# A change to a kernel

A Trainium2 kernel in Tile for eight cores. Each change is traced through the code before it is run; then its result is given, and at the end why.

## The inputs

From the reference program:

~~~python
kernel_name = 'mk_seq_preln_d1_jaxref_r8_a9350a'
~~~

The reference program's inputs, by name, type and shape, before any split over the cores:

~~~text
L0_attn_x: bfloat16 [1, 2048, 128]
L0_attn_Wq: bfloat16 [128, 1024]
L0_attn_bq: bfloat16 [1024]
L0_attn_Wk: bfloat16 [128, 1024]
L0_attn_bk: bfloat16 [1024]
L0_attn_Wv: bfloat16 [128, 1024]
L0_attn_bv: bfloat16 [1024]
L0_attn_Wo: bfloat16 [1024, 128]
L0_attn_bo: bfloat16 [128]
L0_ffn_gate_w: bfloat16 [128, 8]
L0_ffn_w1: bfloat16 [8, 128, 512]
L0_ffn_b1: bfloat16 [8, 512]
L0_ffn_w2: bfloat16 [8, 512, 128]
L0_ffn_b2: bfloat16 [8, 128]
~~~

## The kernel

This version passes the check below.

~~~python
import math
import ml_dtypes
import numpy as np
from concourse import mybir
import concourse.bass as bass
ACT = mybir.ActivationFunctionType
OP = mybir.AluOpType
BF = mybir.dt.bfloat16
F32 = mybir.dt.float32
U32 = mybir.dt.uint32
ENG = mybir.EngineType
GROUPS = [list(range(8))]
ALL = ("core_a", "core_b", "hbm")
def input_shard_spec():
    return {
        "L0_attn_x": (None, ALL, None),
        "L0_ffn_w1": (ALL, None, None),
        "L0_ffn_b1": (ALL, None),
    }
def _tables():
    a = np.arange(2048, dtype=np.float64) * (math.pi / 4096.0)
    cos, tan = np.cos(a), np.tan(a)
    col = np.zeros((8, 128, 6), np.float32)
    row = np.zeros((8, 128, 512), ml_dtypes.bfloat16)
    for r in range(8):
        for t in range(2):
            s = slice(r * 256 + t * 128, r * 256 + t * 128 + 128)
            col[r, :, t] = cos[s]
            col[r, :, 2 + t] = tan[s]
            col[r, :, 4 + t] = 1e-6 / cos[s]
            ratio = 1.0 + tan[s][:, None] * tan[s][None, :]
            row[r, :, 256 + 128 * t:384 + 128 * t] = np.triu(ratio).astype(ml_dtypes.bfloat16)
        row[r, :, 0:256] = tan[r * 256:r * 256 + 256].astype(ml_dtypes.bfloat16)[None, :]
    eye = np.eye(128, dtype=np.float32)
    fold = np.zeros((128, 256), np.float32)
    fold[:, 0:128] = eye - 1.0 / 128.0
    fold[0, 128:256] = 1.0 / 128.0
    return col, row, eye.astype(ml_dtypes.bfloat16), fold.astype(ml_dtypes.bfloat16), eye
def kernel(tc, ins, outs):
    nc = tc.nc
    out = outs[0]
    col_np, row_np, id_np, fold_np, eye_np = _tables()
    col_d = nc.inline_tensor(col_np, name="tab_col")
    row_d = nc.inline_tensor(row_np, name="tab_row")
    id_d = nc.inline_tensor(id_np, name="tab_id")
    fold_d = nc.inline_tensor(fold_np, name="tab_fold")
    eye_d = nc.inline_tensor(eye_np, name="tab_eye")
    order = {ENG.PE, ENG.Activation, ENG.DVE, ENG.Pool, ENG.SP}
    with tc.sbuf_pool(name="sb", bufs=1) as sb, tc.sbuf_pool(name="rot", bufs=4) as rot, \
            tc.psum_pool(name="ps", bufs=1) as psp, tc.manual_schedule(engines=order):
        A0, A1, B0, B1, C0, C1, W0, W1 = range(8)
        gen = [0]
        def bank(b, dtype=F32, shape=None):
            gen[0] += 1
            shape = shape or [128, 1024 if dtype == BF else 512]
            return psp.tile(shape, dtype, name=f"ps{gen[0]}", offset=2048 * b)
        def tl(shape, dtype, name):
            return sb.tile(shape, dtype, name=name)
        def mm(o, lhsT, rhs, start):
            return nc.tensor.matmul(o, lhsT=lhsT, rhs=rhs, start=start, stop=True, skip_group_check=True)
        rc = tl([128, 8, 130], BF, "rc")
        pr_sb = tl([128, 8, 130], BF, "pr_sb")
        w1a = tl([128, 8, 512], BF, "w1a")
        every = [tl([64, 8, 2, 128], BF, f"every{t}") for t in range(2)]
        bkv = tl([128, 512], BF, "bkv")
        nc.gpsimd.memset(bkv[:].bitcast(U32), 0)
        wz = tl([128, 512], BF, "wz")
        nc.vector.memset(wz[:].bitcast(U32), 0)
        mhalf = tl([128, 1], F32, "mhalf")
        nc.vector.memset(mhalf[:], -0.5)
        vcs = [tl([128, 16, 130], BF, f"vcs{t}") for t in range(2)]
        for t in range(2):
            nc.vector.memset(vcs[t][:, :, 64:65], 1.0)
        bp = tl([128, 768], BF, "bp")
        nc.gpsimd.memset(bp[:].bitcast(U32), 0)
        bqp, b1p, b2p = bp[:, 0:128], bp[:, 128:640], bp[:, 640:768]
        pf = tl([128, 8, 130], BF, "pf")
        nc.gpsimd.memset(pf[:, 0, :].bitcast(U32), 0)
        combT = [tl([128, 128], BF, f"combT{t}") for t in range(2)]
        for t in range(2):
            nc.gpsimd.memset(combT[t][:].bitcast(U32), 0)
        def load(eng, shape, dtype, name, src, dst=None):
            t = tl(shape, dtype, name) if dst is None else None
            eng.dma_start(out=t[:] if dst is None else dst, in_=src)
            return t
        x_sb = load(nc.sync, [128, 2, 128], BF, "x_sb", ins["L0_attn_x"][0].rearrange("(t p) d -> p t d", p=128))
        wk = load(nc.scalar, [128, 1024], BF, "wk", ins["L0_attn_Wk"][:, :])
        ident = load(nc.sync, [128, 128], BF, "ident", id_d[:, :])
        load(nc.sync, None, None, None, ins["L0_attn_bk"].ap().rearrange("(a b) -> a b", a=2), bkv[0:2, :])
        wv = load(nc.sync, [128, 1024], BF, "wv", ins["L0_attn_Wv"][:, :])
        pid = nc.scalar.partition_id()
        col = load(nc.scalar, [128, 6], F32, "col", col_d[bass.ds(pid, 1), :, :].squeeze(0))
        bvb = load(nc.sync, [128, 1024], BF, "bvb", ins["L0_attn_bv"][:].unsqueeze(0).broadcast_to((128, 1024)))
        wq = load(nc.sync, [128, 1024], BF, "wq", ins["L0_attn_Wq"][:, :])
        load(nc.sync, None, None, None, ins["L0_attn_bq"].ap().rearrange("(a b) -> a b", a=8), bqp[0:8, :])
        w1o = load(nc.sync, [128, 512], BF, "w1o", ins["L0_ffn_w1"][0])
        load(nc.sync, None, None, None, ins["L0_ffn_b1"][:, :], b1p[0:1, :])
        fold = load(nc.sync, [128, 256], BF, "fold", fold_d[:, :])
        bob = load(nc.sync, [128, 128], BF, "bob", ins["L0_attn_bo"][:].unsqueeze(0).broadcast_to((128, 128)))
        gwb = load(nc.sync, [128, 8], BF, "gwb", ins["L0_ffn_gate_w"][:, :])
        eye = load(nc.sync, [128, 128], F32, "eye", eye_d[:, :])
        load(nc.sync, None, None, None, ins["L0_ffn_b2"][:, :], b2p[0:8, :])
        wo = load(nc.sync, [128, 8, 128], BF, "wo", ins["L0_attn_Wo"].ap().rearrange("(p c) d -> p c d", c=8))
        w2 = tl([128, 8, 4, 128], BF, "w2")
        def load_w2(q):
            s = slice(4 * q, 4 * q + 4)
            nc.sync.dma_start(out=w2[:, s, :, :], in_=ins["L0_ffn_w2"][s].rearrange("e (p c) d -> p e c d", c=4))
        warm = tl([128, 1], F32, "warm")
        nc.scalar.activation(warm[:], mhalf[:], ACT.Gelu)
        row = load(nc.scalar, [128, 512], BF, "row", row_d[bass.ds(pid, 1), :, :].squeeze(0))
        def sel(r, n=128):
            return ident[:, r:r + 1].broadcast_to((128, n))
        dummy = bank(C1)
        for i in range(8):
            mm(dummy[:], wz[:, 0:128], wz[:], True)
        def keep_warm(b, n):
            d = bank(b)
            for i in range(n):
                mm(d[:, 0:256], wz[:, 0:128], wz[:, 0:256], True)
        cc_ctx = tc.collective(replica_groups=GROUPS, sems=5,
                               shared_outs=[rc[:], pr_sb[:], w1a[:], every[0][:], every[1][:]])
        with cc_ctx as cc:
            sem_rc, sem_pr, sem_w1, sem_o0, sem_o1 = cc.sems
            xn = tl([128, 2, 128], BF, "xn")
            xnT = tl([128, 256], BF, "xnT")
            stt = tl([128, 2, 2, 6], F32, "stt")
            mv = tl([128, 2, 2, 2], F32, "mv")
            rs = tl([128, 2, 2], F32, "rs")
            def ln_stats(src, k, t):
                nc.vector.bn_stats(out=stt[:, k, t, :], in_=src)
                nc.vector.bn_aggr(out=mv[:, k, t, :], in_=stt[:, k, t, :])
                nc.vector.tensor_scalar(out=rs[:, k, t:t + 1], in0=mv[:, k, t, 1:2], scalar1=1e-5, scalar2=None, op0=OP.add)
                nc.gpsimd.tensor_tensor(out=rs[:, k, t:t + 1], in0=rs[:, k, t:t + 1], in1=mhalf[:], op=OP.pow)
            def ln_apply(dst, src, k, t):
                nc.vector.tensor_scalar(out=dst, in0=src, scalar1=mv[:, k, t, 0:1], scalar2=rs[:, k, t:t + 1],
                                        op0=OP.subtract, op1=OP.mult)
            for t in range(2):
                ln_stats(x_sb[:, t, :], 0, t)
            kvp = {}
            kvb = {(0, 0, 0): A0, (0, 0, 1): A1, (0, 1, 0): B0, (0, 1, 1): B1,
                   (1, 0, 0): C0, (1, 0, 1): C1, (1, 1, 0): W0, (1, 1, 1): W1}
            def kv_bias(t, kv, h):
                kvp[t, kv, h] = bank(kvb[t, kv, h])
                if kv == 0:
                    mm(kvp[t, kv, h][:], sel(h), bkv[:], True)
            kp = [tl([128, 1024], BF, f"kp{t}") for t in range(2)]
            def vcopy(o, i):
                nc.vector.tensor_copy(out=o, in_=i)
            def kv_mm(t, kv, h):
                ps = kvp[t, kv, h]
                s = slice(512 * h, 512 * h + 512)
                mm(ps[:], xnT[:, 128 * t:128 * t + 128], (wk, wv)[kv][:, s], kv == 1)
                if kv == 0:
                    nc.scalar.activation(kp[t][:, s], ps[:], ACT.Relu, scale=col[:, t:t + 1])
                else:
                    nc.vector.tensor_tensor(out=vcs[t][:, 8 * h:8 * h + 8, 0:64], in0=ps[:].rearrange("p (h d) -> p h d", d=64),
                                            in1=bvb[:, s].rearrange("p (h d) -> p h d", d=64), op=OP.add)
            def v_tan(t, hs=slice(0, 16)):
                nc.vector.tensor_scalar(out=vcs[t][:, hs, 65:130], in0=vcs[t][:, hs, 0:65], scalar1=col[:, 2 + t:3 + t],
                                        scalar2=None, op0=OP.mult)
            def x_tr(t):
                xt = bank((W0, W1)[t], BF)
                nc.tensor.transpose(xt[:, 0:128], xn[:, t, :], ident[:])
                (nc.scalar.copy if t else vcopy)(xnT[:, 128 * t:128 * t + 128], xt[:, 0:128])
            ln_apply(xn[:, 0, :], x_sb[:, 0, :], 0, 0)
            x_tr(0)
            kv_bias(0, 0, 0)
            ln_apply(xn[:, 1, :], x_sb[:, 1, :], 0, 1)
            kv_bias(0, 1, 0)
            kv_mm(0, 1, 0)
            x_tr(1)
            kv_mm(0, 0, 0)
            for t, kv, h in ((0, 1, 1), (0, 0, 1), (1, 1, 0), (1, 0, 0), (1, 1, 1), (1, 0, 1)):
                kv_bias(t, kv, h)
                kv_mm(t, kv, h)
            for h in (0, 8):
                nc.gpsimd.tensor_tensor(out=vcs[0][:, h:h + 8, 65:130], in0=vcs[0][:, h:h + 8, 0:65],
                                        in1=col[:, 2:3].unsqueeze(2).broadcast_to((128, 8, 65)), op=OP.mult)
            v_tan(1, slice(0, 8))
            v_tan(1, slice(8, 16))
            qT = tl([128, 8, 256], BF, "qT")
            qt = tl([128, 8, 256], BF, "qt")
            kT = [tl([128, 8, 128], BF, f"kT{t}") for t in range(2)]
            def q_mm(g, ps):
                for i in range(2):
                    pr = 2 * g + i
                    mm(ps[:, 256 * i:256 * i + 256], bqp, sel(pr, 256), i == 0)
                for i in range(2):
                    pr = 2 * g + i
                    mm(ps[:, 256 * i:256 * i + 256], wq[:, 128 * pr:128 * pr + 128], xnT[:], False)
            def q_act(g, ps):
                s = slice(2 * g, 2 * g + 2)
                nc.scalar.activation(qT[:, s, :], ps[:].rearrange("p (a b) -> p a b", a=2), ACT.Relu)
            def q_tan(eng, g):
                s = slice(2 * g, 2 * g + 2)
                eng.tensor_tensor(out=qt[:, s, :], in0=qT[:, s, :],
                                        in1=row[:, 0:256].unsqueeze(1).broadcast_to((128, 2, 256)), op=OP.mult)
            def k_tr(t, ps):
                for pr in range(8):
                    nc.tensor.transpose(ps[:, 128 * pr:128 * pr + 128], kp[t][:, 128 * pr:128 * pr + 128], ident[:])
            def k_copy(t, ps):
                nc.vector.tensor_copy(out=kT[t][:], in_=ps[:].rearrange("p (a b) -> p a b", a=8))
            st_all = tl([128, 8, 130], BF, "st_all")
            st_0 = tl([128, 8, 130], BF, "st_0")
            def st_mm(t, g, ps, first):
                for i, pr in enumerate(range(2 * g, 2 * g + 2)):
                    for par in range(2):
                        h = 2 * pr + par
                        mm(ps[64 * par:64 * par + 64, i * 130:i * 130 + 130], kp[t][:, 64 * h:64 * h + 64],
                           vcs[t][:, h, :], first and i == 0)
            def st_copy(dst, g, ps, copy):
                copy(dst[:, 2 * g:2 * g + 2, :], ps[:, 0:260].rearrange("p (a f) -> p a f", f=130))
            sbank = [bank(B0), bank(B1), bank(W0), bank(W1)]
            qb = [bank(A0), bank(A1)]
            for t, gs in ((0, (0, 1)), (None, ()), (1, (0, 1)), (0, (2, 3)), (1, (2, 3))):
                for g in gs:
                    st_mm(t, g, sbank[g], t == 0)
                if t == 1:
                    for g in gs:
                        st_copy(st_all, g, sbank[g], nc.scalar.copy if g % 2 else vcopy)
                if t is None:
                    for g in range(2):
                        q_mm(g, qb[g])
                        q_act(g, qb[g])
            inc_rc = cc.remote_dma_broadcast_einops(rc[:], st_all[:], remote_sem=sem_rc, rearrange="R p S f -> S p R f")
            cc.wait_inc(sem_rc, inc_rc, acquire=[rc[:]])
            nc.vector.memset(w2[0:1, 0:4, 0, 0:1], 0.0)
            load_w2(0)
            ktb = bank(C0, BF)
            k_tr(0, ktb)
            k_copy(0, ktb)
            q_tan(nc.gpsimd, 0)
            q_tan(nc.gpsimd, 1)
            qb += [bank(C1), bank(A0)]
            for g in (2, 3):
                q_mm(g, qb[g])
                q_act(g, qb[g])
            q_tan(nc.vector, 2)
            q_tan(nc.gpsimd, 3)
            w1f = tl([128, 512], BF, "w1f")
            o_t = [None, None]
            o_8 = None
            def o_slot(t, pr, par):
                if pr < 7:
                    return o_t[t][:, par, 65 * pr:65 * pr + 65]
                return o_8[:, par, 65 * t:65 * t + 65]
            row_mask = [row[:, 256 + 128 * t:384 + 128 * t] for t in range(2)]
            sms = {}
            def sc_mm(t, quad, ps):
                for i in range(4):
                    pr = 4 * quad + i
                    for par in range(2):
                        r = slice(64 * par, 64 * par + 64)
                        mm(ps[par][:, 128 * i:128 * i + 128], kT[t][r, pr, :], qT[r, pr, 128 * t:128 * t + 128], True)
            raws = {}
            def sc_raw(t, quad, ps, pars=(0, 1)):
                for par in pars:
                    raw = raws[t, quad, par] = rot.tile([128, 4, 128], BF, name="sraw")
                    nc.scalar.copy(raw[:], ps[par][:].rearrange("p (a b) -> p a b", a=4))
            def sc_mul(t, quad, pool=(), pars=(0, 1)):
                for par in pars:
                    sm = sms[t, quad, par] = rot.tile([128, 4, 128], BF, name="smask")
                    (nc.gpsimd if par in pool else nc.vector).tensor_tensor(
                        out=sm[:], in0=raws[t, quad, par][:], in1=row_mask[t].unsqueeze(1).broadcast_to((128, 4, 128)),
                        op=OP.mult)
            def sc_mask(t, quad, ps, pool=(), pars=(0, 1)):
                for par in pars:
                    sc_raw(t, quad, ps, (par,))
                    sc_mul(t, quad, pool, (par,))
            started = set()
            def first(t, pr, par):
                key = (t if pr < 7 else 2, par)
                if key in started:
                    return False
                started.add(key)
                return True
            def intra(t, prs):
                for pr in prs:
                    quad, i = divmod(pr, 4)
                    for par in range(2):
                        mm(o_slot(t, pr, par), sms[t, quad, par][:, i, :], vcs[t][:, 2 * pr + par, 0:65],
                           first(t, pr, par))
            def inter(t, st, prs):
                ts = slice(128 * t, 128 * t + 128)
                for pr in prs:
                    for qq, f in ((qT, 0), (qt, 65)):
                        for par in range(2):
                            r = slice(64 * par, 64 * par + 64)
                            mm(o_slot(t, pr, par), qq[r, pr, ts], st[r, pr, f:f + 65], first(t, pr, par))
            sc0 = [bank(W0), bank(W1)]
            sc_mm(0, 0, sc0)
            sc_raw(0, 0, sc0)
            sc1 = [bank(B0), bank(B1)]
            sc_mm(0, 1, sc1)
            nc.vector.tensor_tensor(out=rc[:, 1:6:2, :], in0=rc[:, 0:5:2, :], in1=rc[:, 1:6:2, :], op=OP.add)
            nc.vector.tensor_tensor(out=pf[:, 3:5, :], in0=rc[:, 1:2, :].broadcast_to((128, 2, 130)), in1=rc[:, 2:4, :], op=OP.add)
            nc.vector.tensor_tensor(out=rc[:, 6, :], in0=rc[:, 5, :], in1=rc[:, 6, :], op=OP.add)
            nc.vector.tensor_copy(out=pf[:, 1:3, :], in_=rc[:, 0:2, :])
            nc.vector.tensor_tensor(out=pf[:, 5:8, :], in0=pf[:, 4:5, :].broadcast_to((128, 3, 130)), in1=rc[:, 4:7, :], op=OP.add)
            nc.vector.memset(w2[0:1, 4:8, 0, 0:1], 0.0)
            load_w2(1)
            inc_pr = cc.remote_dma_broadcast_einops(pr_sb[:], pf[:], remote_sem=sem_pr, rearrange="R p S f -> S p R f")
            cc.wait_inc(sem_pr, inc_pr, acquire=[pr_sb[:]])
            sc_raw(0, 1, sc1)
            sc_mul(0, 0)
            sc_mul(0, 1)
            fb = bank(C1)
            mm(fb[:], fold[:, 0:128], w1o[:], True)
            mm(fb[:], fold[:, 128:256], b1p, False)
            nc.scalar.copy(w1f[:], fb[:])
            inc_w1 = cc.remote_dma_broadcast_einops(w1a[:], w1f[:], remote_sem=sem_w1, repeat="R p f -> S p R f")
            cc.wait_inc(sem_w1, inc_w1, acquire=[w1a[:]])
            ktb = bank(W0, BF)
            k_tr(1, ktb)
            keep_warm(C0, 4)
            o_8 = bank(C0, F32, [128, 2, 512])
            o_t[0] = bank(A0, F32, [128, 2, 512])
            stb = [bank(W1), bank(B0), bank(B1), bank(C1)]
            for g in range(3):
                st_mm(0, g, stb[g], True)
            intra(0, range(4))
            st_mm(0, 3, stb[3], True)
            intra(0, range(4, 8))
            k_copy(1, ktb)
            for g in range(4):
                st_copy(st_0, g, stb[g], vcopy if g % 2 else nc.scalar.copy)
            inter(0, pr_sb, range(8))
            sc0 = [bank(W0), bank(W1)]
            sc_mm(1, 0, sc0)
            o_t[1] = bank(B0, F32, [128, 2, 512])
            xb = tl([128, 2, 128], F32, "xb")
            nc.gpsimd.tensor_tensor(out=xb[:], in0=x_sb[:], in1=bob[:].unsqueeze(1).broadcast_to((128, 2, 128)), op=OP.add)
            gw = tl([128, 8], F32, "gw")
            nc.gpsimd.tensor_copy(out=gw[:], in_=gwb[:])
            o_sb = [tl([128, 8, 2, 64], BF, f"o_sb{t}") for t in range(2)]
            den = [tl([128, 2, 8], F32, f"den{t}") for t in range(2)]
            def o_view(t):
                v = o_t[t][:, :, 0:455].rearrange("p b (a f) -> p b a f", f=65)
                return v, o_8[:, :, 65 * t:65 * t + 65]
            def n_den(t):
                v, v8 = o_view(t)
                e = col[:, 4 + t:5 + t]
                nc.vector.tensor_scalar(out=den[t][:, :, 0:7], in0=v[:, :, :, 64], scalar1=e, scalar2=None, op0=OP.max)
                nc.vector.tensor_scalar(out=den[t][:, :, 7], in0=v8[:, :, 64], scalar1=e, scalar2=None, op0=OP.max)
                nc.vector.reciprocal(den[t][:], den[t][:])
            def n_mul(t, par):
                v, v8 = o_view(t)
                if par < 2:
                    nc.vector.tensor_tensor(out=o_sb[t][:, 0:7, par, :], in0=v[:, par, :, 0:64],
                                            in1=den[t][:, par, 0:7].unsqueeze(2).broadcast_to((128, 7, 64)), op=OP.mult)
                else:
                    nc.vector.tensor_tensor(out=o_sb[t][:, 7, :, :], in0=v8[:, :, 0:64],
                                            in1=den[t][:, :, 7:8].broadcast_to((128, 2, 64)), op=OP.mult)
            def norm(t):
                for par in range(3):
                    n_mul(t, par)
            oT = [tl([128, 8, 128], BF, f"oT{t}") for t in range(2)]
            x2 = tl([128, 2, 128], F32, "x2")
            pb = {}
            def tr_o(t):
                of = o_sb[t][:].rearrange("p a b d -> p (a b d)").rearrange("p (q c) -> p c q", c=8)
                for hf in range(2):
                    pb[t, hf] = bank(((A0, A1), (B0, B1))[t][hf], BF)
                    for c in range(4):
                        nc.tensor.transpose(pb[t, hf][:, 128 * c:128 * c + 128],
                                            of[:, 4 * hf + c, :], ident[:])
            def cp_o(t):
                for hf, copy in enumerate((nc.scalar.copy, vcopy)):
                    copy(oT[t][:, 4 * hf:4 * hf + 4, :], pb[t, hf][:, 0:512].rearrange("p (a b) -> p a b", a=4))
            def wo_mm(t):
                pb[t] = bank((A0, B0)[t])
                for c in range(8):
                    mm(pb[t][:, 0:128], oT[t][:, c, :], wo[:, c, :], c == 0)
            xn2 = tl([128, 2, 128], F32, "xn2")
            xnT2f = tl([128, 256], F32, "xnT2f")
            xnT2 = tl([128, 256], BF, "xnT2")
            top = tl([128, 2, 8], F32, "top")
            df = tl([128, 2, 4], F32, "df")
            comb = tl([128, 2, 8], F32, "comb")
            m12 = tl([128, 2, 2, 8], F32, "m12")
            lgt = tl([128, 2, 8], F32, "lgt")
            lg = {}
            acc0 = tl([128, 2, 128], F32, "acc0")
            def ln2_a(t):
                nc.vector.tensor_tensor(out=x2[:, t, :], in0=pb[t][:, 0:128], in1=xb[:, t, :], op=OP.add)
                ln_stats(x2[:, t, :], 1, t)
            def ln2_b(t):
                ts = slice(128 * t, 128 * t + 128)
                ln_apply(xn2[:, t, :], x2[:, t, :], 1, t)
                tp = bank((A1, B1)[t])
                nc.tensor.transpose(tp[:, 0:128], xn2[:, t, :], eye[:])
                nc.scalar.activation(xnT2[:, ts], tp[:, 0:128], ACT.Copy, bias=1.0)
                nc.scalar.copy(xnT2f[:, ts], tp[:, 0:128])
            def gate_mm(t):
                pb[t] = bank((A0, B0)[t])
                mm(pb[t][:, 0:8], xnT2f[:, 128 * t:128 * t + 128], gw[:], True)
            def gate_a(t):
                lg[t] = lgt[:, t, :]
                nc.scalar.copy(lg[t], pb[t][:, 0:8])
                nc.vector.max(out=top[:, t, :], in_=lg[t])
                nc.vector.tensor_tensor(out=df[:, t, 0:1], in0=top[:, t, 0:1], in1=top[:, t, 1:2], op=OP.subtract)
                nc.scalar.activation(df[:, t, 1:2], df[:, t, 0:1], ACT.Tanh, scale=0.5)
            def gate_b(t):
                nc.vector.tensor_scalar(out=df[:, t, 2:3], in0=df[:, t, 1:2], scalar1=-0.5, scalar2=0.5, op0=OP.mult, op1=OP.add)
                nc.vector.tensor_scalar(out=m12[:, t, 0, :], in0=lg[t], scalar1=top[:, t, 0:1], scalar2=df[:, t, 1:2],
                                        op0=OP.is_equal, op1=OP.mult)
                nc.vector.tensor_scalar(out=m12[:, t, 1, :], in0=lg[t], scalar1=top[:, t, 1:2], scalar2=df[:, t, 2:3],
                                        op0=OP.is_ge, op1=OP.mult)
                nc.vector.tensor_tensor(out=comb[:, t, :], in0=m12[:, t, 0, :], in1=m12[:, t, 1, :], op=OP.add)
            def b2_tr(t):
                pb[t] = bank((A0, B0)[t])
                nc.tensor.transpose(pb[t][0:8, 0:128], comb[:, t, :], eye[:])
                nc.vector.tensor_copy(out=combT[t][0:8, :], in_=pb[t][0:8, 0:128])
            def b2_mm(t):
                pb[t] = bank((A0, B0)[t])
                mm(pb[t][:, 0:128], combT[t][:], b2p, True)
                nc.vector.tensor_tensor(out=acc0[:, t, :], in0=pb[t][:, 0:128], in1=acc[t], op=OP.add)
                acc[t] = acc0[:, t, :]
            hsl = {}
            acc = {0: x2[:, 0, :], 1: x2[:, 1, :]}
            mine = [tl([128, 128], BF, f"mine{t}") for t in range(2)]
            ypl = {}
            def e_h(t, e):
                ps = bank((W0, W1, A1)[(8 * t + e) % 3])
                for c in range(4):
                    mm(ps[:, 128 * c:128 * c + 128], w1a[:, e, c::4], xnT2[:, 128 * t:128 * t + 128], True)
                hs = rot.tile([128, 4, 128], BF, name="hs")
                nc.scalar.activation(hs[:], ps[:].rearrange("p (a b) -> p a b", a=4), ACT.Gelu)
                hsl[t, e] = hs
            def e_y(t, e):
                ps = ypl[t, e] = bank((C0, C1, A0)[(8 * t + e) % 3])
                for c in range(4):
                    mm(ps[:, 0:128], hsl[t, e][:, c, :], w2[:, e, c, :], c == 0)
            def e_acc(t, e):
                nacc = mine[t][:] if e == 7 else rot.tile([128, 128], F32, name="acc")[:]
                nc.vector.scalar_tensor_tensor(out=nacc, in0=ypl[t, e][:, 0:128], scalar=comb[:, t, e:e + 1], in1=acc[t],
                                               op0=OP.mult, op1=OP.add)
                acc[t] = nacc
            n_den(0)
            norm(0)
            sc_mask(1, 0, sc0)
            inter(1, st_0, range(7))
            inter(1, pr_sb, range(7))
            sc1 = [bank(W0), bank(W1)]
            sc_mm(1, 1, sc1)
            tr_o(0)
            cp_o(0)
            intra(1, range(4))
            wo_mm(0)
            keep_warm(A1, 10)
            sc_mask(1, 1, sc1, (), (0,))
            ln2_a(0)
            sc_mask(1, 1, sc1, (), (1,))
            intra(1, range(4, 8))
            inter(1, st_0, [7])
            inter(1, pr_sb, [7])
            ln2_b(0)
            n_den(1)
            n_mul(1, 0)
            n_mul(1, 1)
            n_mul(1, 2)
            e_h(0, 0)
            e_h(0, 1)
            gate_mm(0)
            gate_a(0)
            tr_o(1)
            cp_o(1)
            e_h(0, 2)
            e_y(0, 0)
            gate_b(0)
            wo_mm(1)
            ln2_a(1)
            e_h(0, 3)
            e_y(0, 1)
            e_acc(0, 0)
            e_h(0, 4)
            e_y(0, 2)
            e_acc(0, 1)
            e_h(0, 5)
            e_y(0, 3)
            e_h(0, 6)
            ln2_b(1)
            e_acc(0, 2)
            e_acc(0, 3)
            e_y(0, 4)
            e_h(0, 7)
            e_y(0, 5)
            e_acc(0, 4)
            gate_mm(1)
            gate_a(1)
            e_h(1, 0)
            e_acc(0, 5)
            e_y(0, 6)
            gate_b(1)
            e_acc(0, 6)
            e_h(1, 1)
            e_y(0, 7)
            b2_tr(0)
            b2_mm(0)
            e_acc(0, 7)
            def send(t, sem):
                inc = cc.remote_dma_broadcast_einops(every[t][:], mine[t][:], remote_sem=sem,
                                                     repeat="R (p b) d -> S p R b d", sizes={"b": 2})
                cc.wait_inc(sem, inc, acquire=[every[t][:]])
                nc.sync.dma_start(out=out[0].rearrange("(r t p b) d -> t p r (b d)", r=8, t=2, b=2)[t],
                                  in_=every[t][:].rearrange("p r b d -> p r (b d)"))
            send(0, sem_o0)
            for e in range(8):
                if e < 6:
                    e_h(1, e + 2)
                e_y(1, e)
                e_acc(1, e)
                if e == 1:
                    b2_tr(1)
                    b2_mm(1)
            send(1, sem_o1)
~~~

## The check

Each version is built for the chip and then run in the instruction-level simulator with its race detector on. The run must end, and the outputs must be finite and agree with the reference within bounds. A version can fail by a data race, a semaphore race, a deadlock, NaN or inf, wrong values, a read of memory that it has not written, or a refusal by the build. The simulator fills memory that was never written with NaN and refuses most reads of bytes that still belong to an earlier tile. Tile gives a tile its slot at its first write; tiles of one tag take their slots in the order in which the code first writes them, while other ready work may be reordered; a deadlock over slots is found when the kernel is built.

## Change 1, to the kernel above

~~~diff
--- before.py
+++ after.py
@@ -219,31 +219,33 @@
                     for g in gs:
                         st_copy(st_all, g, sbank[g], nc.scalar.copy if g % 2 else vcopy)
                 if t is None:
-                    for g in range(2):
-                        q_mm(g, qb[g])
-                        q_act(g, qb[g])
+                    q_mm(0, qb[0])
+                    q_act(0, qb[0])
+                    q_tan(nc.gpsimd, 0)
             inc_rc = cc.remote_dma_broadcast_einops(rc[:], st_all[:], remote_sem=sem_rc, rearrange="R p S f -> S p R f")
             cc.wait_inc(sem_rc, inc_rc, acquire=[rc[:]])
             nc.vector.memset(w2[0:1, 0:4, 0, 0:1], 0.0)
             load_w2(0)
+            q_mm(1, qb[1])
+            q_act(1, qb[1])
+            q_tan(nc.gpsimd, 1)
             ktb = bank(C0, BF)
             k_tr(0, ktb)
             k_copy(0, ktb)
-            q_tan(nc.gpsimd, 0)
-            q_tan(nc.gpsimd, 1)
             qb += [bank(C1), bank(A0)]
             for g in (2, 3):
                 q_mm(g, qb[g])
                 q_act(g, qb[g])
-            q_tan(nc.vector, 2)
-            q_tan(nc.gpsimd, 3)
+                q_tan(nc.gpsimd, g)
             w1f = tl([128, 512], BF, "w1f")
-            o_t = [None, None]
-            o_8 = None
+            o_ab, o_c = [None, None], [None, None]
             def o_slot(t, pr, par):
-                if pr < 7:
-                    return o_t[t][:, par, 65 * pr:65 * pr + 65]
-                return o_8[:, par, 65 * t:65 * t + 65]
+                b, i = ((0, pr) if pr < 6 else (2, pr - 4)) if par == 0 else ((2, pr) if pr < 2 else (1, pr - 2))
+                o = o_c[t][:, 65 * i:65 * i + 65] if b == 2 else o_ab[t][:, b, 65 * i:65 * i + 65]
+                return b, o
+            def o_banks(t):
+                o_ab[t] = bank((A0, B0)[t], F32, [128, 2, 512])
+                o_c[t] = bank((C0, C1)[t])
             row_mask = [row[:, 256 + 128 * t:384 + 128 * t] for t in range(2)]
             sms = {}
             def sc_mm(t, quad, ps):
@@ -268,25 +270,22 @@
                     sc_raw(t, quad, ps, (par,))
                     sc_mul(t, quad, pool, (par,))
             started = set()
-            def first(t, pr, par):
-                key = (t if pr < 7 else 2, par)
-                if key in started:
-                    return False
-                started.add(key)
-                return True
+            def o_mm(t, pr, par, lhsT, rhs):
+                b, o = o_slot(t, pr, par)
+                mm(o, lhsT, rhs, (t, b) not in started)
+                started.add((t, b))
             def intra(t, prs):
                 for pr in prs:
                     quad, i = divmod(pr, 4)
                     for par in range(2):
-                        mm(o_slot(t, pr, par), sms[t, quad, par][:, i, :], vcs[t][:, 2 * pr + par, 0:65],
-                           first(t, pr, par))
+                        o_mm(t, pr, par, sms[t, quad, par][:, i, :], vcs[t][:, 2 * pr + par, 0:65])
             def inter(t, st, prs):
                 ts = slice(128 * t, 128 * t + 128)
                 for pr in prs:
                     for qq, f in ((qT, 0), (qt, 65)):
                         for par in range(2):
                             r = slice(64 * par, 64 * par + 64)
-                            mm(o_slot(t, pr, par), qq[r, pr, ts], st[r, pr, f:f + 65], first(t, pr, par))
+                            o_mm(t, pr, par, qq[r, pr, ts], st[r, pr, f:f + 65])
             sc0 = [bank(W0), bank(W1)]
             sc_mm(0, 0, sc0)
             sc_raw(0, 0, sc0)
@@ -313,64 +312,68 @@
             ktb = bank(W0, BF)
             k_tr(1, ktb)
             keep_warm(C0, 4)
-            o_8 = bank(C0, F32, [128, 2, 512])
-            o_t[0] = bank(A0, F32, [128, 2, 512])
+            o_banks(0)
             stb = [bank(W1), bank(B0), bank(B1), bank(C1)]
             for g in range(3):
                 st_mm(0, g, stb[g], True)
             intra(0, range(4))
             st_mm(0, 3, stb[3], True)
-            intra(0, range(4, 8))
             k_copy(1, ktb)
             for g in range(4):
                 st_copy(st_0, g, stb[g], vcopy if g % 2 else nc.scalar.copy)
             inter(0, pr_sb, range(8))
+            intra(0, range(4, 8))
             sc0 = [bank(W0), bank(W1)]
             sc_mm(1, 0, sc0)
-            o_t[1] = bank(B0, F32, [128, 2, 512])
-            xb = tl([128, 2, 128], F32, "xb")
-            nc.gpsimd.tensor_tensor(out=xb[:], in0=x_sb[:], in1=bob[:].unsqueeze(1).broadcast_to((128, 2, 128)), op=OP.add)
+            o_banks(1)
             gw = tl([128, 8], F32, "gw")
             nc.gpsimd.tensor_copy(out=gw[:], in_=gwb[:])
-            o_sb = [tl([128, 8, 2, 64], BF, f"o_sb{t}") for t in range(2)]
-            den = [tl([128, 2, 8], F32, f"den{t}") for t in range(2)]
-            def o_view(t):
-                v = o_t[t][:, :, 0:455].rearrange("p b (a f) -> p b a f", f=65)
-                return v, o_8[:, :, 65 * t:65 * t + 65]
-            def n_den(t):
-                v, v8 = o_view(t)
-                e = col[:, 4 + t:5 + t]
-                nc.vector.tensor_scalar(out=den[t][:, :, 0:7], in0=v[:, :, :, 64], scalar1=e, scalar2=None, op0=OP.max)
-                nc.vector.tensor_scalar(out=den[t][:, :, 7], in0=v8[:, :, 64], scalar1=e, scalar2=None, op0=OP.max)
-                nc.vector.reciprocal(den[t][:], den[t][:])
-            def n_mul(t, par):
-                v, v8 = o_view(t)
-                if par < 2:
-                    nc.vector.tensor_tensor(out=o_sb[t][:, 0:7, par, :], in0=v[:, par, :, 0:64],
-                                            in1=den[t][:, par, 0:7].unsqueeze(2).broadcast_to((128, 7, 64)), op=OP.mult)
-                else:
-                    nc.vector.tensor_tensor(out=o_sb[t][:, 7, :, :], in0=v8[:, :, 0:64],
-                                            in1=den[t][:, :, 7:8].broadcast_to((128, 2, 64)), op=OP.mult)
-            def norm(t):
-                for par in range(3):
-                    n_mul(t, par)
+            o_sb = [tl([128, 16, 64], BF, f"o_sb{t}") for t in range(2)]
+            den = [tl([128, 16], F32, f"den{t}") for t in range(2)]
+            c_heads = (1, 3, 12, 14)
+            def n_den(t, parts):
+                for c in parts:
+                    n, d = (4, den[t][:, 12:16]) if c else (12, den[t][:, 0:12].rearrange("p (b a) -> p b a", b=2))
+                    o = (o_c[t][:, 0:260].rearrange("p (a f) -> p a f", f=65)[:, :, 64] if c else
+                         o_ab[t][:, :, 0:390].rearrange("p b (a f) -> p b a f", f=65)[:, :, :, 64])
+                    nc.vector.tensor_scalar(out=d, in0=o, scalar1=col[:, 4 + t:5 + t], scalar2=None, op0=OP.max)
+                    nc.vector.reciprocal(d, d)
+            def n_ab(t, b):
+                v = o_ab[t][:, b, 0:390].rearrange("p (a f) -> p a f", f=65)
+                h = slice(5, 16, 2) if b else slice(0, 12, 2)
+                nc.vector.tensor_tensor(out=o_sb[t][:, h, :], in0=v[:, :, 0:64],
+                                        in1=den[t][:, 6 * b:6 * b + 6].unsqueeze(2).broadcast_to((128, 6, 64)), op=OP.mult)
+            def n_c_act(t):
+                for i, h in enumerate(c_heads):
+                    nc.scalar.activation(o_sb[t][:, h, :], o_c[t][:, 65 * i:65 * i + 64], ACT.Copy, scale=den[t][:, 12 + i:13 + i])
+            def n_c(t):
+                v = o_c[t][:, 0:260].rearrange("p (a f) -> p a f", f=65)
+                for i, h in ((0, 1), (2, 12)):
+                    nc.vector.tensor_tensor(out=o_sb[t][:, h:h + 3:2, :], in0=v[:, i:i + 2, 0:64],
+                                            in1=den[t][:, 12 + i:14 + i].unsqueeze(2).broadcast_to((128, 2, 64)), op=OP.mult)
             oT = [tl([128, 8, 128], BF, f"oT{t}") for t in range(2)]
-            x2 = tl([128, 2, 128], F32, "x2")
+            x2 = tl([128, 128], F32, "x2")
             pb = {}
+            parts = (range(0, 3), range(3, 8))
             def tr_o(t):
-                of = o_sb[t][:].rearrange("p a b d -> p (a b d)").rearrange("p (q c) -> p c q", c=8)
+                of = o_sb[t][:].rearrange("p h d -> p (h d)").rearrange("p (q c) -> p c q", c=8)
                 for hf in range(2):
                     pb[t, hf] = bank(((A0, A1), (B0, B1))[t][hf], BF)
-                    for c in range(4):
-                        nc.tensor.transpose(pb[t, hf][:, 128 * c:128 * c + 128],
-                                            of[:, 4 * hf + c, :], ident[:])
+                    for i, c in enumerate(parts[hf]):
+                        nc.tensor.transpose(pb[t, hf][:, 128 * i:128 * i + 128], of[:, c, :], ident[:])
             def cp_o(t):
                 for hf, copy in enumerate((nc.scalar.copy, vcopy)):
-                    copy(oT[t][:, 4 * hf:4 * hf + 4, :], pb[t, hf][:, 0:512].rearrange("p (a b) -> p a b", a=4))
+                    n = len(parts[hf])
+                    copy(oT[t][:, parts[hf][0]:parts[hf][0] + n, :],
+                         pb[t, hf][:, 0:128 * n].rearrange("p (a b) -> p a b", a=n))
+            yp = {}
+            def resid(t):
+                yp[t] = bank((C0, C1)[t])
+                mm(yp[t][:, 0:128], ident[:], x_sb[:, t, :], True)
+                mm(yp[t][:, 0:128], ident[:], bob[:], False)
             def wo_mm(t):
-                pb[t] = bank((A0, B0)[t])
                 for c in range(8):
-                    mm(pb[t][:, 0:128], oT[t][:, c, :], wo[:, c, :], c == 0)
+                    mm(yp[t][:, 0:128], oT[t][:, c, :], wo[:, c, :], False)
             xn2 = tl([128, 2, 128], F32, "xn2")
             xnT2f = tl([128, 256], F32, "xnT2f")
             xnT2 = tl([128, 256], BF, "xnT2")
@@ -378,25 +381,27 @@
             df = tl([128, 2, 4], F32, "df")
             comb = tl([128, 2, 8], F32, "comb")
             m12 = tl([128, 2, 2, 8], F32, "m12")
-            lgt = tl([128, 2, 8], F32, "lgt")
+            lgt = tl([128, 8], F32, "lgt")
             lg = {}
-            acc0 = tl([128, 2, 128], F32, "acc0")
+            acc0 = tl([128, 128], F32, "acc0")
             def ln2_a(t):
-                nc.vector.tensor_tensor(out=x2[:, t, :], in0=pb[t][:, 0:128], in1=xb[:, t, :], op=OP.add)
-                ln_stats(x2[:, t, :], 1, t)
+                ln_stats(yp[t][:, 0:128], 1, t)
             def ln2_b(t):
                 ts = slice(128 * t, 128 * t + 128)
-                ln_apply(xn2[:, t, :], x2[:, t, :], 1, t)
+                ln_apply(xn2[:, t, :], yp[t][:, 0:128], 1, t)
                 tp = bank((A1, B1)[t])
                 nc.tensor.transpose(tp[:, 0:128], xn2[:, t, :], eye[:])
+                if t == 0:
+                    nc.scalar.copy(x2[:], yp[t][:, 0:128])
                 nc.scalar.activation(xnT2[:, ts], tp[:, 0:128], ACT.Copy, bias=1.0)
                 nc.scalar.copy(xnT2f[:, ts], tp[:, 0:128])
             def gate_mm(t):
-                pb[t] = bank((A0, B0)[t])
-                mm(pb[t][:, 0:8], xnT2f[:, 128 * t:128 * t + 128], gw[:], True)
+                lg[t] = bank((A0, B1)[t])[:, 0:8]
+                mm(lg[t], xnT2f[:, 128 * t:128 * t + 128], gw[:], True)
             def gate_a(t):
-                lg[t] = lgt[:, t, :]
-                nc.scalar.copy(lg[t], pb[t][:, 0:8])
+                if t:
+                    nc.scalar.copy(lgt[:], lg[t])
+                    lg[t] = lgt[:]
                 nc.vector.max(out=top[:, t, :], in_=lg[t])
                 nc.vector.tensor_tensor(out=df[:, t, 0:1], in0=top[:, t, 0:1], in1=top[:, t, 1:2], op=OP.subtract)
                 nc.scalar.activation(df[:, t, 1:2], df[:, t, 0:1], ACT.Tanh, scale=0.5)
@@ -408,16 +413,22 @@
                                         op0=OP.is_ge, op1=OP.mult)
                 nc.vector.tensor_tensor(out=comb[:, t, :], in0=m12[:, t, 0, :], in1=m12[:, t, 1, :], op=OP.add)
             def b2_tr(t):
-                pb[t] = bank((A0, B0)[t])
-                nc.tensor.transpose(pb[t][0:8, 0:128], comb[:, t, :], eye[:])
-                nc.vector.tensor_copy(out=combT[t][0:8, :], in_=pb[t][0:8, 0:128])
+                ps = bank(B1)
+                nc.tensor.transpose(ps[0:8, 0:128], comb[:, t, :], eye[:])
+                nc.vector.tensor_copy(out=combT[t][0:8, :], in_=ps[0:8, 0:128])
             def b2_mm(t):
-                pb[t] = bank((A0, B0)[t])
-                mm(pb[t][:, 0:128], combT[t][:], b2p, True)
-                nc.vector.tensor_tensor(out=acc0[:, t, :], in0=pb[t][:, 0:128], in1=acc[t], op=OP.add)
-                acc[t] = acc0[:, t, :]
+                if t:
+                    mm(yp[1][:, 0:128], combT[1][:], b2p, False)
+                    nc.scalar.copy(acc0[:], yp[1][:, 0:128])
+                    acc[1] = acc0[:]
+                else:
+                    ps = bank(B1)
+                    mm(ps[:, 0:128], combT[0][:], b2p, True)
+                    nacc = rot.tile([128, 128], F32, name="acc")[:]
+                    nc.vector.tensor_tensor(out=nacc, in0=ps[:, 0:128], in1=acc[0], op=OP.add)
+                    acc[0] = nacc
             hsl = {}
-            acc = {0: x2[:, 0, :], 1: x2[:, 1, :]}
+            acc = {0: x2[:]}
             mine = [tl([128, 128], BF, f"mine{t}") for t in range(2)]
             ypl = {}
             def e_h(t, e):
@@ -428,7 +439,7 @@
                 nc.scalar.activation(hs[:], ps[:].rearrange("p (a b) -> p a b", a=4), ACT.Gelu)
                 hsl[t, e] = hs
             def e_y(t, e):
-                ps = ypl[t, e] = bank((C0, C1, A0)[(8 * t + e) % 3])
+                ps = ypl[t, e] = bank((C0, A0, B0)[(8 * t + e) % 3])
                 for c in range(4):
                     mm(ps[:, 0:128], hsl[t, e][:, c, :], w2[:, e, c, :], c == 0)
             def e_acc(t, e):
@@ -436,68 +447,72 @@
                 nc.vector.scalar_tensor_tensor(out=nacc, in0=ypl[t, e][:, 0:128], scalar=comb[:, t, e:e + 1], in1=acc[t],
                                                op0=OP.mult, op1=OP.add)
                 acc[t] = nacc
-            n_den(0)
-            norm(0)
-            sc_mask(1, 0, sc0)
-            inter(1, st_0, range(7))
-            inter(1, pr_sb, range(7))
+            n_den(0, (1, 0))
+            n_c_act(0)
+            n_ab(0, 0)
+            n_ab(0, 1)
+            sc_mask(1, 0, sc0, (0,))
+            inter(1, st_0, range(8))
+            inter(1, pr_sb, range(8))
+            tr_o(0)
+            cp_o(0)
+            resid(0)
             sc1 = [bank(W0), bank(W1)]
             sc_mm(1, 1, sc1)
-            tr_o(0)
-            cp_o(0)
+            sc_raw(1, 1, sc1)
             intra(1, range(4))
             wo_mm(0)
             keep_warm(A1, 10)
-            sc_mask(1, 1, sc1, (), (0,))
             ln2_a(0)
-            sc_mask(1, 1, sc1, (), (1,))
+            sc_mul(1, 1, (), (0,))
+            ln2_b(0)
+            sc_mul(1, 1, (), (1,))
             intra(1, range(4, 8))
-            inter(1, st_0, [7])
-            inter(1, pr_sb, [7])
-            ln2_b(0)
-            n_den(1)
-            n_mul(1, 0)
-            n_mul(1, 1)
-            n_mul(1, 2)
+            n_den(1, (0, 1))
+            n_ab(1, 0)
+            n_ab(1, 1)
+            n_c(1)
             e_h(0, 0)
             e_h(0, 1)
             gate_mm(0)
             gate_a(0)
+            e_h(0, 2)
+            e_y(0, 0)
             tr_o(1)
             cp_o(1)
-            e_h(0, 2)
-            e_y(0, 0)
             gate_b(0)
-            wo_mm(1)
-            ln2_a(1)
             e_h(0, 3)
             e_y(0, 1)
+            resid(1)
+            wo_mm(1)
             e_acc(0, 0)
+            ln2_a(1)
+            e_acc(0, 1)
             e_h(0, 4)
             e_y(0, 2)
-            e_acc(0, 1)
             e_h(0, 5)
             e_y(0, 3)
+            e_acc(0, 2)
             e_h(0, 6)
+            e_y(0, 4)
             ln2_b(1)
-            e_acc(0, 2)
             e_acc(0, 3)
-            e_y(0, 4)
             e_h(0, 7)
             e_y(0, 5)
             e_acc(0, 4)
             gate_mm(1)
             gate_a(1)
             e_h(1, 0)
+            e_y(0, 6)
             e_acc(0, 5)
-            e_y(0, 6)
             gate_b(1)
-            e_acc(0, 6)
+            b2_tr(0)
             e_h(1, 1)
             e_y(0, 7)
-            b2_tr(0)
             b2_mm(0)
+            e_acc(0, 6)
             e_acc(0, 7)
+            b2_tr(1)
             def send(t, sem):
                 inc = cc.remote_dma_broadcast_einops(every[t][:], mine[t][:], remote_sem=sem,
                                                      repeat="R (p b) d -> S p R b d", sizes={"b": 2})
@@ -509,8 +524,7 @@
                 if e < 6:
                     e_h(1, e + 2)
                 e_y(1, e)
+                if e == 0:
+                    b2_mm(1)
                 e_acc(1, e)
-                if e == 1:
-                    b2_tr(1)
-                    b2_mm(1)
             send(1, sem_o1)
~~~

### Trace

1. Hunks in the diff's order.
   - q hunk: `q_mm(0)`/`q_act(0)` stay in the state loop and `q_tan(nc.gpsimd, 0)` moves into it. Group 1 moves behind the rc broadcast. All `q_tan` go to gpsimd (banks A0, A1, C1; `qT`, `qt`).
   - Output slots: `o_t`/`o_8` become `o_ab[t]` (A0+A1 or B0+B1) and `o_c[t]` (C0 or C1). `o_mm` keys its start flag on (t, b).
   - `intra(0, range(4, 8))` moves behind `inter(0, ...)`. `xb` is dropped.
   - `den`, `o_sb`, `n_den`, `n_ab`, `n_c_act`, `n_c` are rewritten. `tr_o`/`cp_o` split 3 and 5.
   - `resid` puts x and bo into PSUM `yp[t]` (C0, C1), and `wo_mm` accumulates there. LN2 reads PSUM.
   - `gate_mm` uses A0/B1, `lg[0]` stays in PSUM, and `b2_tr`/`b2_mm` use B1 or `yp[1]`.
   - `e_y` banks become (C0, A0, B0), and the tail order changes.

2. q hunk. `qT` slices 0:2, 2:4, 4:6 and 6:8 are all written before `sc_mm(0, 0, sc0)`, and `qt` before `inter`. `qb[3]` takes A0 from `qb[0]`, whose only reader `q_act(0)` comes earlier. `q_tan(nc.gpsimd, 0)` now precedes the broadcast. It needs `row` (a DMA) and `q_act(0)`, neither of which needs the broadcast, so there is no cycle.

3. Slot map.
   - par 0: pr 0..5 go to b=0, i=0..5 (heads 0,2..10). pr 6,7 go to b=2, i=2,3 (heads 12,14).
   - par 1: pr 0,1 go to b=2, i=0,1 (heads 1,3). pr 2..7 go to b=1, i=0..5 (heads 5..15).
   - These are 16 distinct slots, the widest ending at 390 or 260 columns, inside 512.
   - Readers: `slice(0, 12, 2)` gives six even heads, `slice(5, 16, 2)` gives 5..15, and `c_heads = (1, 3, 12, 14)` matches. `n_c` with h=1 gives 1:4:2 = 1,3, and with h=12 gives 12:15:2 = 12,14, with den columns 12:14 and 14:16. Flattening `[128,16,64]` equals the old `[8,2,64]`. The map holds.

4. Do the start flags clear partial sums? The Trainium skill's PSUM page says a first matmul clears written-bits of the whole bank, and later ones overwrite where the bit is clear.
   - t=0: `intra(0, range(4))` starts b0 at pr 0, b2 at pr 0 par 1, and b1 at pr 2 par 1. Each is the first write in its bank, and every later slot is flagged False.
   - t=1: `inter(1, st_0, range(8))` starts the three the same way.
   - Each output covers 128 partitions, so no stale quadrant arises. One start per bank closes it.

5. Bank succession up to the first normalisation.
   - C0: `ktb` (read by `k_copy(0)`), the keep-warm tile, then `o_c[0]`.
   - C1: `qb[2]`, `fb`, `stb[3]`, then `o_c[1]`.
   - A0/A1: `qb[3]`/`qb[1]` then `o_ab[0]`.
   - B0/B1: `sc1`, `stb[1]`/`stb[2]`, then `o_ab[1]`.
   - Every reader stands before the first write of the follower. `o_c[1]` is first written in `inter(1, st_0, ...)`, after `st_copy(st_0, 3)`. The old overlap of `o_8` with `stb[3]` is gone.

6. Rotating tags. The "sraw" tiles are (0,0),(0,1),(1,0),(1,1), two each. (1,1) reuses slots of (0,1), released by `sc_mul(0, 1)`. smask (1,0) reuses (0,0), read by `intra(0, range(4))`. smask (1,1) reuses (0,1), read by the moved `intra(0, range(4, 8))`. That block precedes `intra(1, ...)` on PE and waits on none of the later masks. No slot cycle.

7. Normalisation for t=0.
   - `n_den(0, (1, 0))`: c=1 has d [128,4] from `o_c`; c=0 has d [128,2,6] from [128,2,6]. Shapes agree, and all of den 0:16 is written before use.
   - `n_c_act` reads PSUM and writes bf16 SBUF with `scale=den[...]` of [128,1]. The ScalarE page allows a per-partition scale pointer, and Copy leaves the default bias. Is a Copy with pointer scale refused? The page says id 128/129 get special operand handling without naming a ban, so a small doubt stays.
   - gpsimd in `sc_mask(1, 0, sc0, (0,))` reads SBUF `raws`, not PSUM, so it is legal.

8. `tr_o`/`cp_o`. Half 0 holds c=0..2 in 384 columns. Half 1 holds c=3..7 in 640 columns of a 1024-column bf16 bank. The copies fill `oT` 0:3 and 3:8, all eight chunks that `wo_mm` reads. A0/A1 were last read by `n_den`/`n_ab`.

9. `resid`. `ident.T @ x_sb` starts the bank, `ident.T @ bob` adds the broadcast bo, and `wo_mm` adds eight products with start False. Does anything clear C0 in between for t=0? Between them stand `sc_mm(1,1)` on W0/W1 and `intra(1, range(4))` on B0, B1, C1. No. For t=1 `resid(1)` and `wo_mm(1)` are adjacent. The sum equals old x2.

10. Lifetime of `yp[0]`. Readers: `bn_stats`, `ln_apply`, and `nc.scalar.copy(x2[:], ...)`. The next C0 tile is `e_y(0, 0)`, issued after `ln2_b(0)`, so it waits on copies that need only earlier PE work. DVE and ACT both read C0, and Tile serialises a same-bank pair of engines within one tensor. `acc[0]` is `x2`, written before `e_acc(0, 0)`.

11. Gate. `lg[0]` lives in A0 until `gate_b(0)`. The next A0 writer is `e_y(0, 1)`, behind it. On DVE `cp_o(1)` stands before `gate_b(0)` and needs `tr_o(1)`, which PE issues before `e_y(0, 1)`, so there is no cycle. For t=1, `tp` B1, `lg[1]` B1 (copied to `lgt`), the `b2_tr(0)` tile, the `b2_mm(0)` tile and the `b2_tr(1)` tile follow each other, each read before the next.

12. Expert banks.
   - `e_y` index 0: C0, 1: A0, 2: B0 (prior `pb[1,0]`, read by `cp_o(1)`), 3: C0 (`e_acc(0,0)` earlier), 4: A0 (`e_acc(0,1)` earlier), 5: B0 (`e_acc(0,2)` earlier), 6: C0 (`e_acc(0,3)`), 7: A0 (`e_acc(0,4)`), 8: B0 (`e_acc(0,5)`).
   - `e_h`: W0, W1, A1 in turn; index 2 on A1 follows `tp`, read twice by ACT.
   - hs, four slots: `e_h(0,4)` needs `e_y(0,0)`, `e_h(0,7)` needs `e_y(0,3)`, `e_h(1,0)` needs `e_y(0,4)`, `e_h(1,1)` needs `e_y(0,5)`, and `e_h(1,2)` needs `e_y(0,6)`. All are issued earlier on PE.

13. b2. For t=0, `b2_mm(0)` adds between `e_acc(0,5)` and `e_acc(0,6)`; `e_acc(0,7)` still writes `mine[0]`. For t=1, `mm(yp[1]..., False)` runs after `ln_apply` read yp[1]. C1 has had no start since `resid(1)`, so the bits are set and it adds. `acc[1]` is set by `b2_mm(1)` at e == 0, before `e_acc(1, 0)`. `combT[1]` comes from `b2_tr(1)` after `gate_b(1)`. No missing key.

14. DVE operands. `b2_mm(0)` has one PSUM input, `e_acc` one, and the gate ops PSUM in0 with SBUF pointer scalars. `bn_stats` reads fp32 PSUM. No instruction takes two PSUM tensors. Removing `xb` leaves no user.

15. Weighing. No fault was found. The riskiest new access is the late accumulation of b2 into `yp[1]` on C1, closed by the `e_y` bank list (C0, A0, B0) and by `b2_tr` using B1, which leave C1 untouched. The residual doubt is the Copy activation with pointer scale. The forecast is that the version passes.

Verdict before the run: it passes the check (chance of passing: 87 in 100).

### Result

The version failed with a data race.

~~~text
concourse.bass_interp.WorkerRaceCondition: Worker process crashed during simulation: 5 (exit code 1)
Worker 5 raised bass_rust.PsumBankConflict: PSUM bank conflict (core 4): PE WRITE(ps29_387) and the earlier PE WRITE(ps29_387) both use PSUM bank 4, partitions 0-31, and nothing orders them: the earlier instruction is PE instruction #280 and engine PE is only synchronized with PE instructions through #216. PSUM collision: two Tensor Engine matmuls from different row tiles (stationary operands at SBUF partitions 64 and 0, tiling mode 64x128) write the same PSUM bank quadrant (partitions 0-127 and 0-127) without ordering. The PE array runs different row tiles of one tiling mode concurrently; on  [cut]
Prior Instruction I-428 :  PE Matmult out=[dt.float32@ps29_387_set+65:[[512, 128], [1, 65]]] in=[dt.bfloat16@pr_sb_106_set+66755:[[1040, 64], [1, 65]], dt.bfloat16@qt_233_set+131328:[[2048, 64], [1, 128]]] start_tensor_calc=False stop_tensor_calc=True tile_size=(64, 128) tile_position=(64, 0) ldweights=False  layer=timed_kernel
Current Instruction I-445 :  PE Matmult out=[dt.float32@ps29_387_set+130:[[512, 128], [1, 65]]] in=[dt.bfloat16@pr_sb_106_set+780:[[1040, 64], [1, 65]], dt.bfloat16@qT_232_set+1536:[[2048, 64], [1, 128]]] start_tensor_calc=False stop_tensor_calc=True tile_size=(64, 128) tile_position=(0, 0) ldweights=False  layer=timed_kernel
Prior Instruction Traceback:
File "kernel.py", line 324, in kernel
inter(0, pr_sb, range(8))
File "kernel.py", line 288, in inter
o_mm(t, pr, par, qq[r, pr, ts], st[r, pr, f:f + 65])
File "kernel.py", line 275, in o_mm
mm(o, lhsT, rhs, (t, b) not in started)
File "kernel.py", line 60, in mm
return nc.tensor.matmul(o, lhsT=lhsT, rhs=rhs, start=start, s
~~~

## Trying a fix

The message names two writes of `ps29` on bank 4, C0, the tile `o_c[0]`. Prior I-428 is head 3 (pr 1, par 1, column 65, `qt`), row tile 64; current I-445 is head 12 (pr 6, par 0, column 130, `qT`), row tile 0. `inter` slices 64 rows by `par`, and the new `o_slot` puts both parities into b == 2. PE is synchronised only through #216, and the earlier write is #280. The old slots kept one parity per bank. `o_c[1]` in C1 has the same mix. A repair must leave one row tile per bank. Eight 65-column slots exceed 512 columns, so sorting by parity needs a fourth bank. Zero-padded states over all 128 rows keep three banks and remove the small row tiles from C0 and C1.

~~~diff
--- before.py
+++ after.py
@@ -271,4 +271,7 @@
                     sc_mul(t, quad, pool, (par,))
             started = set()
+            cpad = [tl([128, 4, 130], BF, f"cpad{i}") for i in range(2)]
+            for c in cpad:
+                nc.vector.memset(c[:], 0.0)
             def o_mm(t, pr, par, lhsT, rhs):
                 b, o = o_slot(t, pr, par)
@@ -285,6 +288,10 @@
                     for qq, f in ((qT, 0), (qt, 65)):
                         for par in range(2):
-                            r = slice(64 * par, 64 * par + 64)
-                            o_mm(t, pr, par, qq[r, pr, ts], st[r, pr, f:f + 65])
+                            if o_slot(t, pr, par)[0] == 2:
+                                i = pr if par else pr - 4
+                                o_mm(t, pr, par, qq[:, pr, ts], cpad[int(st is st_0)][:, i, f:f + 65])
+                            else:
+                                r = slice(64 * par, 64 * par + 64)
+                                o_mm(t, pr, par, qq[r, pr, ts], st[r, pr, f:f + 65])
             sc0 = [bank(W0), bank(W1)]
             sc_mm(0, 0, sc0)
@@ -322,4 +329,7 @@
             for g in range(4):
                 st_copy(st_0, g, stb[g], vcopy if g % 2 else nc.scalar.copy)
+            for c, src in zip(cpad, (pr_sb, st_0)):
+                vcopy(c[64:128, 0:2, :], src[64:128, 0:2, :])
+                vcopy(c[0:64, 2:4, :], src[0:64, 6:8, :])
             inter(0, pr_sb, range(8))
             intra(0, range(4, 8))
~~~

C0 and C1 then receive only 128-row matmuls from `intra` and `inter`; the A and B banks keep one parity each. Zero rows cancel the other head exactly, and start flags are unchanged. The padding takes 2080 bytes per partition. The DVE copies wait for `pr_sb`, whose broadcast is issued earlier, so no cycle is expected. The remaining risk is a second fault in the later, not yet simulated part, such as the Copy activation with a pointer scale or the residual kept in PSUM. Chance of passing: 83 in 100.

The patched version passed the check.

The pass bears out that two row tiles in one bank were the fault: the patched version keeps the change's three banks and no longer raises the conflict, though it was not run on a chip. The patch cures it for `o_c[0]` and `o_c[1]` alike. It gives up half-height matmuls in C0 and C1; the full-height `inter` matmuls there now wait for DVE copies into `cpad`. No run tested the C1 half alone. The statement above that a repair must leave one row tile per bank is too strict: two row tiles may write one bank quadrant if a wait orders the writes.

## Why change 1 failed

The rule stands in the message and on the Trainium skill's PSUM page: different row tiles of one mode may not write one bank quadrant unsynchronised, even at disjoint columns. Before the change, indexing the bank by `par` protected these lines. The page measures error 1004 and bad sums, but also says that matmuls start and end in program order; whether this pair, with sixteen matmuls between, would overlap on a chip is unclear.

The trace in hindsight. Step 3 ended "The map holds" and step 4 "One start per bank closes it". They checked only columns, heads and written-bits. Neither asked which row tile writes each bank, though `r = slice(64 * par, 64 * par + 64)` in `inter` makes par the row tile and step 3's own list put par 0 and par 1 together in b=2. Step 4 cited the PSUM page for the bits and skipped its warning on row tiles. Step 15 therefore named the wrong riskiest access. The doubt in step 7 was unfounded: the patched version keeps the Copy activation with a `den` slice as scale, and it passes.

To carry over. When a change repacks matmul outputs over PSUM banks, list for each bank the start partition of the operands of every matmul on fewer than 128 rows that writes it. Writes from two different row tiles of one tiling mode into one bank quadrant with neither a wait nor an explicit drain to order them are a fault, even at disjoint columns.
